# Filler matmuls on the tensor engine at start-up and in the tail, and a new order for the last rstd and mask work on Pool

A Trainium2 kernel in raw Bass, reviewed for correctness before it was run.

## The reference

~~~python
import numpy as np
import jax
import jax.numpy as jnp
def _softmax(x, axis=-1):
    return jax.nn.softmax(x, axis=axis)
def _gelu(x):
    return jax.nn.gelu(x, approximate=True)
def _silu(x):
    return jax.nn.silu(x)
def _sigmoid(x):
    return jax.nn.sigmoid(x)
def _layernorm(x, axis=-1, eps=1e-05):
    m = jnp.mean(x, axis=axis, keepdims=True)
    v = jnp.var(x, axis=axis, keepdims=True)
    return (x - m) / jnp.sqrt(v + eps)
def _scatter_add(tgt, idx, src, axis=0):
    return tgt.at[idx].add(src)
def _segment_sum(src, seg, n):
    return jax.ops.segment_sum(src, seg, n)
kernel_name = 'mk_seq_postln_d1_jaxref_r8_d03870'
def setup_inputs(seed: int=0):
    np.random.seed(seed)
    _w = jnp.asarray
    def _L0_attn_setup():
        import jax, jax.numpy as jnp
        import numpy as np
        import math
        D_MODEL = 128
        NUM_HEADS = 16
        HEAD = D_MODEL // NUM_HEADS
        EPS = 1e-05
        def _layernorm(x, w, b):
            mean = jnp.mean(x, axis=-1, keepdims=True)
            var = jnp.var(x, axis=-1, keepdims=True)
            return (x - mean) * w / jnp.sqrt(var + EPS) + b
        key = jax.random.key(seed)
        ks = jax.random.split(key, 5)
        x = jax.random.normal(ks[0], (2, 256, D_MODEL), dtype=jnp.float32)
        wq = jax.random.uniform(ks[1], (NUM_HEADS, D_MODEL, HEAD), dtype=jnp.float32) * 0.02
        wk = jax.random.uniform(ks[2], (NUM_HEADS, D_MODEL, HEAD), dtype=jnp.float32) * 0.02
        wv = jax.random.uniform(ks[3], (NUM_HEADS, D_MODEL, HEAD), dtype=jnp.float32) * 0.02
        wo = jax.random.uniform(ks[4], (D_MODEL, D_MODEL), dtype=jnp.float32) * 0.02
        ln_w = jnp.ones((D_MODEL,), dtype=jnp.float32)
        ln_b = jnp.zeros((D_MODEL,), dtype=jnp.float32)
        return {'x': x, 'ln_w': ln_w, 'ln_b': ln_b, 'wq': wq, 'wk': wk, 'wv': wv, 'wo': wo}
    _L0_attn_in = _L0_attn_setup()
    def _L0_ffn_setup():
        import jax, jax.numpy as jnp
        import numpy as np
        ALPHA = 1.0
        key = jax.random.key(seed)
        ks = jax.random.split(key, 7)
        B, S, IN, OUT = (8, 1024, 128, 128)
        RANK, DDIM, UDIM = (4, 100, 50)
        return {'hidden_states': jax.random.normal(ks[0], (B, S, IN), dtype=jnp.float32), 'W': jax.random.normal(ks[1], (OUT, IN), dtype=jnp.float32) * 0.02, 'b': jax.random.normal(ks[2], (OUT,), dtype=jnp.float32) * 0.02, 'lora_down': jax.random.normal(ks[3], (RANK, DDIM), dtype=jnp.float32) * 0.1, 'lora_up': jax.random.normal(ks[4], (UDIM, RANK), dtype=jnp.float32) * 0.1, 'down_aux': jax.random.normal(ks[5], (DDIM, IN), dtype=jnp.float32) * 0.03, 'up_aux': jax.random.normal(ks[6], (OUT, UDIM), dtype=jnp.float32) * 0.03}
    _L0_ffn_in = _L0_ffn_setup()
    _d = {'L0_attn_x': _L0_attn_in['x'], 'L0_attn_ln_w': _L0_attn_in['ln_w'], 'L0_attn_ln_b': _L0_attn_in['ln_b'], 'L0_attn_wq': _L0_attn_in['wq'], 'L0_attn_wk': _L0_attn_in['wk'], 'L0_attn_wv': _L0_attn_in['wv'], 'L0_attn_wo': _L0_attn_in['wo'], 'L0_ffn_W': _L0_ffn_in['W'], 'L0_ffn_b': _L0_ffn_in['b'], 'L0_ffn_lora_down': _L0_ffn_in['lora_down'], 'L0_ffn_lora_up': _L0_ffn_in['lora_up'], 'L0_ffn_down_aux': _L0_ffn_in['down_aux'], 'L0_ffn_up_aux': _L0_ffn_in['up_aux']}
    _x0 = _d['L0_attn_x']
    _d['L0_attn_x'] = jax.random.normal(jax.random.fold_in(jax.random.key(seed), 1), (32, 256, 128), dtype=_x0.dtype)
    del _x0
    return _d
def reference(L0_attn_x, L0_attn_ln_w, L0_attn_ln_b, L0_attn_wq, L0_attn_wk, L0_attn_wv, L0_attn_wo, L0_ffn_W, L0_ffn_b, L0_ffn_lora_down, L0_ffn_lora_up, L0_ffn_down_aux, L0_ffn_up_aux):
    def _L0_attn_ref(x, ln_w, ln_b, wq, wk, wv, wo):
        import jax, jax.numpy as jnp
        import numpy as np
        import math
        D_MODEL = 128
        NUM_HEADS = 16
        HEAD = D_MODEL // NUM_HEADS
        EPS = 1e-05
        def _layernorm(x, w, b):
            mean = jnp.mean(x, axis=-1, keepdims=True)
            var = jnp.var(x, axis=-1, keepdims=True)
            return (x - mean) * w / jnp.sqrt(var + EPS) + b
        y = _layernorm(x, ln_w, ln_b)
        seq_len = y.shape[-2]
        q = jnp.einsum('bsd,hde->bhse', y, wq)
        k = jnp.einsum('bsd,hde->bhse', y, wk)
        v = jnp.einsum('bsd,hde->bhse', y, wv)
        scores = jnp.einsum('bhse,bhte->bhst', q, k) / math.sqrt(HEAD)
        causal = jnp.triu(jnp.full((seq_len, seq_len), -jnp.inf, dtype=scores.dtype), k=1)
        scores = scores + causal
        weights = jax.nn.softmax(scores, axis=-1)
        attn = jnp.einsum('bhst,bhte->bshe', weights, v)
        attn = attn.reshape(*attn.shape[:-2], -1)
        out = attn @ wo
        return out + x
    def _L0_ffn_ref(hidden_states, W, b, lora_down, lora_up, down_aux, up_aux):
        import jax, jax.numpy as jnp
        import numpy as np
        ALPHA = 1.0
        lilora_weight = up_aux @ (lora_up @ (lora_down @ down_aux))
        base = jnp.einsum('bsi,oi->bso', hidden_states, W) + b
        delta = jnp.einsum('bsi,oi->bso', hidden_states, lilora_weight)
        return base + ALPHA * delta
    x = L0_attn_x
    x = _layernorm(x + _L0_attn_ref(x, L0_attn_ln_w, L0_attn_ln_b, L0_attn_wq, L0_attn_wk, L0_attn_wv, L0_attn_wo), axis=-1)
    x = _layernorm(x + _L0_ffn_ref(x, L0_ffn_W, L0_ffn_b, L0_ffn_lora_down, L0_ffn_lora_up, L0_ffn_down_aux, L0_ffn_up_aux), axis=-1)
    return x
_drawn_inputs = setup_inputs
def setup_inputs(seed=0):
    import zlib
    import numpy as np
    out = dict(_drawn_inputs(seed))
    spreads = {'L0_attn_ln_w': (1.0, 0.6), 'L0_attn_ln_b': (0.0, 0.8)}
    factors = {'L0_attn_wq': 8.0,
     'L0_attn_wk': 8.0,
     'L0_attn_wv': 8.0,
     'L0_attn_wo': 8.0,
     'L0_ffn_b': 8.553,
     'L0_ffn_lora_down': 3.965,
     'L0_ffn_lora_up': 4.372,
     'L0_ffn_down_aux': 3.672,
     'L0_ffn_up_aux': 4.074}
    for name, (base, spread) in spreads.items():
        noise = np.random.default_rng([zlib.crc32(name.encode()), seed]).standard_normal(out[name].shape)
        drawn = base * np.exp(spread * noise) if base else spread * noise
        out[name] = jnp.asarray(drawn.astype(out[name].dtype))
    for name, factor in factors.items():
        out[name] = (out[name] * factor).astype(out[name].dtype)
    return out
~~~

## The kernel before

This version passed the check below.

Parts that the change does not touch are left out, as marked.

~~~python
from contextlib import ExitStack
import concourse.bass as bass
from concourse import mybir
F32 = mybir.dt.float32
BF16 = mybir.dt.bfloat16
ALU = mybir.AluOpType
ACT = mybir.ActivationFunctionType
AX = mybir.AxisListType
P = 128
BATCHES, SEQ, D = 32, 256, 128
HEADS = 16
HD = D // HEADS
NB = SEQ // P
PARTS = 3
PART_ROWS = PARTS * HD
SPLIT_ROWS = PARTS * PART_ROWS
MAX_PARTS = 2
SCORE_ROWS = SPLIT_ROWS + MAX_PARTS
GROUP = 4
GROUPS = HEADS // GROUP
HALF = HEADS // 2
HALVES = HEADS // HALF
VW = P // GROUP
SUB = VW // 2
VBLOCK = VW + SUB
PW = SEQ + P
EPS = 1e-5
SCALE = float(HD) ** -0.5
RING = 4
STEP_FROM, LOOP_FROM, LOOP_TO, STEP_TO = 2, 8, 28, 29
RANK, DDIM, UDIM = 4, 100, 50
NORMS = 3
Q_SCALE = 2.0 ** -72
RUN = 3
Q_MASK = [2.0 ** 70, 2.0 ** -5, 2.0 ** -80]
K_MASK = [0.0, -(2.0 ** -94), -(2.0 ** -19)]
K_AFTER = -(2.0 ** 56)
UNITS = 12
SCORE_BANKS = 3
SCORE_BANK = [0, 1, 2] * 4 + [0, 1, 2, 1]
# ... lines 41 to 45 left out
def head(slot):
    return slot // HALF * HALF + 2 * (slot % GROUP) + slot % HALF // GROUP
class Iteration:
    def __init__(self, eng, base, u, cache):
# ... lines 50 to 79 left out
def build(nc, x, ln_w, ln_b, wq, wk, wv, wo, w_t, bias, down_t, up_t, down_aux, up_aux_t, out):
    with ExitStack() as ctx:
        def sb(name, shape, dt=F32):
            return ctx.enter_context(nc.sbuf_tensor(name, shape, dt))
        def sem(name):
            return ctx.enter_context(nc.semaphore(name))
        def sems(name, n):
            return [sem(f"{name}{i}") for i in range(n)]
        def bank(name):
            return ctx.enter_context(nc.psum_tensor(name, [P, 512], F32))
        max_bank = [bank(f"max_bank{i}") for i in range(2)]
        score_bank = [bank(f"score_bank{i}") for i in range(SCORE_BANKS)]
        pv_bank = bank("pv_bank")
        bank6 = bank("bank6")
        bank7 = bank("bank7")
        ident = sb("ident", [P, P])
        center = sb("center", [P, P])
        ident_b = sb("ident_b", [P, P], BF16)
        mask_q, mask_k = sb("mask_q", [P, P], BF16), sb("mask_k", [P, P], BF16)
        ones_row, warm = sb("ones_row", [1, P]), sb("warm", [1, P])
# ... lines 100 to 138 left out
        q_rows = nc.dram_tensor("q_rows", [(PART_ROWS + MAX_PARTS) * HEADS, SEQ], BF16).ap()
        k_rows = nc.dram_tensor("k_rows", [(2 * PARTS - 1) * P, SEQ], BF16).ap()
# ... lines 141 to 169 left out
        s_lstat, s_lmv = sem("last_stats"), sem("last_mean_var")
        s_lve, s_lrs = sem("last_variance_plus_eps"), sem("last_rstd")
        first_weights = [(lnw_s, ln_w), (lnb_s, ln_b), (wq_s, wq), (wk_s, wk)]
        weights = [(wv_s, wv), (wo_s, wo), (w_raw, w_t), (bias_row, bias), (down_s, down_t), (up_s, up_t),
                   (daux_s, down_aux), (uaux_s, up_aux_t)]
        N_W1, N_W = 16 * len(first_weights), 16 * len(weights)
        N_CONST = 7
        N_MASKS = 4 + 2 * RUN
        EXPAND = 16 * 2 * PARTS
        STORES = 16 * 2
        MAX_ROWS = 16 * MAX_PARTS
# ... lines 181 to 186 left out
        Z_AT, F_AT = -6, -7
# ... lines 188 to 314 left out
        def _(pool):
            pool.memset(ident[:, :], 0.0).then_inc(s_const, 1)
            pool.memset(ident_b[:, :], 0.0).then_inc(s_const, 1)
            pool.memset(center[:, :], -1.0 / D).then_inc(s_const, 1)
            pool.memset(power[:, :], -0.5).then_inc(s_const, 1)
            pool.wait_ge(s_const, 4)
            for m, fill in ((ident, 1.0), (ident_b, 1.0), (center, 1.0 - 1.0 / D)):
                pool.affine_select(out=m[:, :], in_=m[:, :], compare_op=ALU.not_equal, fill=fill,
                                   base=0, pattern=[[-1, P]], channel_multiplier=1).then_inc(s_const, 1)
# ... lines 324 to 381 left out
            def mask(it, o, group):
                pool.wait_ge(s_exp[GROUP * group + GROUP - 1], it.done(o))
                if not it.static:
                    alone(pool, "pool")
                t = probs[:, GROUP * group:GROUP * group + GROUP, :].rearrange("p h (c s) -> p (h c) s", s=SEQ)[:, :, 0:P]
                pool.affine_select(out=t, in_=t, compare_op=ALU.is_ge, fill=0.0, base=0,
                                   pattern=[[0, GROUP * NB], [1, P]], channel_multiplier=-1)\
                    .then_inc(s_mask[group], 1)
            def last_rstd(nth, o, of_f):
                k, turn = (2, o - F_AT) if of_f else (1, o - Z_AT)
                p, c = turn % 2, slice(k * NB, k * NB + NB)
                pool.wait_ge(s_lmv, nth)
                pool.tensor_scalar(ve[:, c], mv[p][:, c, 1:2].rearrange("p n o -> p (n o)"), EPS, None, ALU.add)\
                    .then_inc(s_lve, 1)
                pool.wait_ge(s_lve, nth)
                pool.tensor_tensor(rs[p][:, c], ve[:, c], power[:, c], ALU.pow).then_inc(s_lrs, 1)
            def mask_last_heads(first, n):
                pool.wait_ge(s_exp[first + n - 1], BATCHES)
                t = probs[:, first:first + n, :].rearrange("p h (c s) -> p (h c) s", s=SEQ)[:, :, 0:P]
                pool.affine_select(out=t, in_=t, compare_op=ALU.is_ge, fill=0.0, base=0,
                                   pattern=[[0, n * NB], [1, P]], channel_multiplier=-1)\
                    .then_inc(s_mask[GROUPS - 1], 1)
            def first(at):
                rstd(at, 0)
                fill_v(0)
                make_masks()
                rstd(at, 1)
                normalize_x(at, 1)
                fill_v(1)
                rstd(at, 2)
                normalize_x(at, 2)
                fill_v(2)
                third_parts(at, 1)
                rstd(at, 3)
                normalize_x(at, 3)
                split_maxima(at, 0)
                third_parts(at, 2)
                rstd(at, 4)
                fill_v(3)
                normalize_x(at, 4)
                mask(at, 0, 0)
                mask(at, 0, 1)
                split_maxima(at, 1)
                third_parts(at, 3)
                mask(at, 0, 2)
                mask(at, 0, 3)
                mask(at, 1, 0)
                rstd(at, 5)
                mask(at, 1, 1)
                split_maxima(at, 2)
                third_parts(at, 4)
                mask(at, 1, 2)
                normalize_x(at, 5)
            def step(it):
                if it.runs(-1):
                    mask(it, -1, 3)
                if it.runs(0):
                    mask(it, 0, 0)
                    mask(it, 0, 1)
                if it.runs(1):
                    split_maxima(it, 1)
                if it.runs(3):
                    third_parts(it, 3)
                if norms(it, 4):
                    rstd(it, 4)
                if it.runs(4):
                    normalize_x(it, 4)
                if it.runs(0):
                    mask(it, 0, 2)
            def last(at):
                mask(at, 29, 0)
                mask(at, 28, 3)
                split_maxima(at, 30)
                mask(at, 29, 1)
                rstd(at, 33)
                mask(at, 29, 2)
                mask(at, 29, 3)
                mask(at, 30, 0)
                mask(at, 30, 1)
                split_maxima(at, 31)
                rstd(at, 34)
                mask(at, 30, 2)
                mask(at, 30, 3)
                mask(at, 31, 0)
                rstd(at, 35)
                mask(at, 31, 1)
                mask(at, 31, 2)
                last_rstd(1, 29, True)
                mask_last_heads(HEADS - GROUP, GROUP - 1)
                mask_last_heads(HEADS - 1, 1)
                last_rstd(2, 30, False)
                last_rstd(3, 30, True)
                last_rstd(4, 31, False)
                last_rstd(5, 31, True)
            iterate(pool, first, step, last)
        @block.scalar
        def _(act):
            def exp(it, o, h):
                act.wait_ge(s_score[h], it.done(o))
                if h % GROUP == 0 and (it.static or h in (8,)):
                    act.wait_ge(s_pv[h // GROUP], it.done(o - 1))
                act.activation(probs[:, h, 0:PW], score_bank[SCORE_BANK[h]][:, 0:PW], ACT.Exp, scale=SCALE / Q_SCALE)\
                    .then_inc(s_exp[h], 1)
            def copy_maxT(it, o):
                act.wait_ge(s_mTp, it.done(o))
                if it.static:
                    act.wait_ge(s_mrow, it.done(o - 1, MAX_ROWS))
                act.activation(mT[:, :], bank6[:, :].bitcast(BF16)[0:MAX_PARTS * HEADS, 0:SEQ], ACT.Copy)\
                    .then_inc(s_mT, 1)
            def copy_pv(it, o, half):
                act.wait_ge(s_pv[2 * half + 1], it.done(o))
                if it.static:
                    act.wait_ge(s_ot[half], it.done(o - 1))
                act.activation(pv_s[half][:, :], pv_bank[:, 0:SEQ], ACT.Copy).then_inc(s_pvs[half], 1)
            def first_parts(it, o):
                act.wait_ge(s_qk, it.done(o))
                act.wait_ge(s_q_stored, it.done(o - 1, 16))
                act.wait_ge(s_stored, it.done(o - 1, STORES))
                act.activation(parts[:, 0, :, :], bank6[:, :].rearrange("p (a s) -> p a s", a=2), ACT.Copy)\
                    .then_inc(s_p1, 1)
            def second_parts(it, o):
                act.wait_ge(s_rest, it.done(o))
                act.activation(parts[:, 1, :, :], rest[:, :, :], ACT.Copy).then_inc(s_p2, 1)
            def copy_v(it, o):
                act.wait_ge(s_v, it.done(o))
                if it.static:
                    act.wait_ge(s_vfill, 2 * min(RING, it.base + o + 1))
                    act.wait_ge(s_pv[GROUPS - 1], it.done(o - RING))
                act.activation(v_ext[it.ring(o)][:, :, :, SUB:SUB + HD],
                               bank7[:, 0:SEQ].rearrange("p (n h e) -> p n h e", n=NB, h=HEADS), ACT.Copy)\
                    .then_inc(s_vx, 1)
            def scale_yT(it, o):
                act.wait_ge(s_xT, it.done(o))
                if it.static:
                    act.wait_ge(s_w1, N_W1)
                    act.wait_ge(s_v, it.done(o - 1))
                act.activation(yT[:, :], bank6[:, 0:SEQ], ACT.Identity, bias=lnb_s[:, :], scale=lnw_s[:, :])\
                    .then_inc(s_yT, 1)
            def copy_attnT(it, o):
                act.wait_ge(s_aT, it.done(o))
                if it.static:
                    act.wait_ge(s_wo, it.done(o - 1))
                act.activation(attnT[:, :], bank7[:, 0:SEQ], ACT.Copy).then_inc(s_aTs, 1)
            def copy_zT(it, o):
                act.wait_ge(s_zT, it.done(o))
                if it.static:
                    act.wait_ge(s_ff, it.done(o - 1))
                act.activation(zT[:, :], bank6[:, 0:SEQ], ACT.Copy).then_inc(s_zTs, 1)
            def normalize_f(it, o, *made):
                act.wait_ge(*(made or (s_rs, turns(it, o - F_AT))))
                act.wait_ge(s_st, it.done(o - 2, 16))
                r = rs[it.parity(o - F_AT)]
                for n in range(NB):
                    ins = act.activation(y[it.parity(o)][:, n, :], f[it.parity(o)][:, n, :], ACT.Copy,
                                         scale=r[:, 2 * NB + n:2 * NB + n + 1])
                ins.then_inc(s_y, 1)
            def first(at):
                scale_yT(at, 0)
                first_parts(at, 0)
                copy_v(at, 0)
                second_parts(at, 0)
                scale_yT(at, 1)
                first_parts(at, 1)
                second_parts(at, 1)
                scale_yT(at, 2)
                copy_v(at, 1)
                first_parts(at, 2)
                copy_v(at, 2)
                second_parts(at, 2)
                copy_maxT(at, 0)
                scale_yT(at, 3)
                exp(at, 0, 0)
                exp(at, 0, 1)
                exp(at, 0, 2)
                exp(at, 0, 3)
                exp(at, 0, 4)
# ... lines 558 to 721 left out
        def _(dve):
# ... lines 723 to 750 left out
            def fill_queries(slot):
                dve.wait_ge(s_mask_made, N_MASKS)
                dve.tensor_copy(qx[slot][64:P, :, :].rearrange("p h (n s) -> p (h n) s", s=P),
                                mask_q[64:P, :].rearrange("p (o s) -> p o s", o=1).to_broadcast([64, HEADS * NB, P]))\
                    .then_inc(s_slot[slot], 1)
            def fill_keys(slot):
                dve.wait_ge(s_mask_made, N_MASKS)
                dve.tensor_copy(kx[slot][64:P, :, :].rearrange("p h (n s) -> p (h n) s", s=P),
                                mask_k[64:P, :].rearrange("p (o s) -> p o s", o=1).to_broadcast([64, HEADS * NB, P]))\
                    .then_inc(s_slot[slot], 1)
            def normalize_x(it, o):
# ... lines 762 to 829 left out
            def row_max(it, o, unit):
# ... lines 831 to 835 left out
                if kind == 0:
                    to, of = m[:, 0, quad * GROUP:quad * GROUP + GROUP], b[:, :].rearrange("p (h s) -> p h s", s=P)
                else:
                    h = quad * GROUP + 2 * (kind - 1)
                    to, of = m[:, 1, h:h + 2], b[:, :].rearrange("p (h s) -> p h s", s=SEQ)
                dve.tensor_reduce(to, of, AX.X, ALU.max).then_inc(s_mread[unit], 1)
# ... lines 842 to 852 left out
            def divide(it, o, half, bank=bank7):
# ... lines 854 to 858 left out
                dve.tensor_tensor(attn[:, :, half * HALF * HD:(half + 1) * HALF * HD].rearrange("p n (c e) -> p n c e", c=HALF),
                                  pvT(bank)[:, :, :, 0:HD],
                                  rden[half][:, :, :].rearrange("p n (c o) -> p n c o", o=1).to_broadcast([P, NB, HALF, HD]),
                                  ALU.mult).then_inc(s_norm[half], 1)
            def residual(it, o):
# ... lines 864 to 1009 left out
            def last(at):
# ... lines 1011 to 1044 left out
                normalize_f(at, 28)
                last_norm(1, 29, True)
                residual(at, 30)
                reciprocals(at, 31, 0, max_bank[0])
                divide(at, 31, 0, max_bank[0])
                last_norm(2, 30, False)
                reciprocals(at, 31, 1, score_bank[0])
                divide(at, 31, 1, score_bank[0])
                scale_ff(at, 30, max_bank[1], (s_lrs, 2))
                last_norm(3, 30, True)
                residual(at, 31)
                last_norm(4, 31, False)
                scale_ff(at, 31, max_bank[0], (s_lrs, 4))
                last_norm(5, 31, True)
                normalize_f(at, 31, s_lrs, 5)
            iterate(dve, first, step, last)
        @block.tensor
        def _(pe):
            def low_rank(stage):
                if stage == 0:
                    pe.wait_ge(s_ones, 1)
                    pe.wait_ge(s_w, N_W)
                    pe.matmul(pv_bank[:, 0:D], bias_row[:, :], ones_row[:, :], start=True, stop=True)
                    ins = pe.matmul(pv_bank[0:RANK, D:2 * D], down_s[:, :], daux_s[:, :], start=True, stop=True)
                elif stage == 1:
                    pe.wait_ge(s_lowc, 1)
                    ins = pe.matmul(pv_bank[0:UDIM, 0:D], up_s[:, :], low1[:, :], start=True, stop=True)
                elif stage == 2:
                    pe.wait_ge(s_lowc, 2)
                    ins = pe.matmul(pv_bank[:, 0:D], low2[:, :], uaux_s[:, :], start=True, stop=True)
                elif stage == 3:
                    pe.wait_ge(s_lowc, 4)
                    pe.matmul(pv_bank[:, D:2 * D], bias_t[:, :], center[:, :], start=True, stop=True)
                    ins = pe.matmul(pv_bank[:, 0:D], wi_s[:, :], center[:, :], start=True, stop=True)
                else:
                    pe.wait_ge(s_lowc, 5)
                    ins = pe.matmul(pv_bank[:, 0:D], wc_s[:, :], center[:, :], start=True, stop=True)
                ins.then_inc(s_low, 1)
            def bank_free(it, *users):
# ... lines 1084 to 1087 left out
            def max_scores(it, o, unit):
# ... lines 1089 to 1091 left out
                    pe.wait_ge(s_expand[unit // (UNITS // HALVES)], it.done(o, EXPAND))
                pe.wait_ge(s_mread[(unit - 2) % UNITS], it.done(o if unit >= 2 else o - 1))
                b = max_bank[unit % 2]
                if kind == 0:
                    for g in range(GROUP):
                        h = quad * GROUP + g
                        ins = pe.matmul(b[:, g * P:g * P + P], q[:, h, 0:P], k[:, h, 0:P], start=True, stop=True)
                else:
                    for g in range(2):
                        h = quad * GROUP + 2 * (kind - 1) + g
                        pe.matmul(b[:, g * SEQ:g * SEQ + P], q[:, h, P:SEQ], k[:, h, P:SEQ], start=True, stop=True)
                        ins = pe.matmul(b[:, g * SEQ + P:g * SEQ + SEQ], q[0:SCORE_ROWS, h, P:SEQ],
                                        k[0:SCORE_ROWS, h, 0:P], start=True, stop=True)
                ins.then_inc(s_mscore[unit], 1)
            def scores(it, o, h):
                q, k, i = qx[it.ring(o)], kx[it.ring(o)], head(h)
                if h == 0:
                    pe.wait_ge(s_mrow, it.done(o, MAX_ROWS))
                last = last_in_bank(h)
                if it.static or h > 0:
                    pe.wait_ge(s_exp[last % HEADS], it.done(o if last >= 0 else o - 1))
                b = score_bank[SCORE_BANK[h]]
                pe.matmul(b[:, 0:SEQ], k[0:SCORE_ROWS, i, 0:P], q[0:SCORE_ROWS, i, :], start=True, stop=True)
                pe.matmul(b[:, SEQ:PW], k[0:SCORE_ROWS, i, P:SEQ], q[0:SCORE_ROWS, i, P:SEQ],
                          start=True, stop=True).then_inc(s_score[h], 1)
            def pv(it, o, group):
                r, sub = it.ring(o), group % 2
                pe.wait_ge(s_mask[group], it.done(o))
                if it.static:
                    if it.base + o == 0:
                        pe.wait_ge(s_lowc, 6)
                    if group == 0:
                        pe.wait_ge(s_vx, it.done(o))
                    if sub == 0:
                        pe.wait_ge(s_pvs[1 - group // 2], it.done(o - 1 + group // 2))
                window = slice(0, VW) if sub else slice(SUB, SUB + VW)
                for n in range(NB):
                    for g in range(GROUP):
                        h = GROUP * group + g
                        ins = pe.matmul(pv_bank[VW * g:VW * g + VW, n * P:SEQ], v_ext[r][:, n, head(h), window],
                                        probs[:, h, 0:SEQ] if n == 0 else probs[:, h, SEQ:PW],
                                        start=(n == 0 and sub == 0), stop=(n == NB - 1 and sub == 1),
                                        skip_group_check=True)
                ins.then_inc(s_pv[group], 1)
            def transpose2(to, source, signal):
                for n in range(NB):
                    ins = pe.transpose(to[:, n * P:n * P + P], source(n), ident[:, :])
                ins.then_inc(signal, 1)
            def linear(to, source, weight, signal):
                for n in range(NB):
                    ins = pe.matmul(to[:, n * D:n * D + D], source[:, n * P:n * P + P], weight[:, :],
                                    start=True, stop=True)
                ins.then_inc(signal, 1)
            def pv_last_heads(first, n):
                pe.wait_ge(s_mask[GROUPS - 1], BATCHES + (first + n == HEADS))
                window = slice(0, VW)
                for b in range(NB):
                    for h in range(first, first + n):
                        g = h % GROUP
                        ins = pe.matmul(pv_bank[VW * g:VW * g + VW, b * P:SEQ], v_ext[(BATCHES - 1) % RING][:, b, head(h), window],
                                        probs[:, h, 0:SEQ] if b == 0 else probs[:, h, SEQ:PW],
                                        start=False, stop=b == NB - 1, skip_group_check=True)
                if first + n == HEADS:
                    ins.then_inc(s_pv[GROUPS - 1], 1)
            def pv_transpose(it, o, half, bank=bank7):
                if it.static or half in ():
                    pe.wait_ge(s_pvs[half], it.done(o))
                transpose2(bank, lambda n: pv_s[half][:, n * P:n * P + P], s_ot[half])
            def attn_transpose(it, o):
                if it.static:
                    pe.wait_ge(s_norm[0], it.done(o))
                if it.static:
                    pe.wait_ge(s_norm[1], it.done(o))
                transpose2(bank7, lambda n: attn[:, n, :], s_aT)
            def project(it, o):
                pe.wait_ge(s_aTs, it.done(o))
                linear(bank7, attnT, wo_s, s_wo)
            def z_transpose(it, o):
                if it.static:
                    pe.wait_ge(s_z, it.done(o))
                transpose2(bank6, lambda n: z[:, n, :], s_zT)
            def feed_forward(it, o, bank=bank7):
                if it.static:
                    pe.wait_ge(s_zTs, it.done(o))
                linear(bank, zT, wf_s, s_ff)
            def x_transpose(it, o):
                pe.wait_ge(s_xhat, it.done(o))
                transpose2(bank6, lambda n: xhat[:, n, :], s_xT)
            def queries_keys(it, o):
                if it.static:
                    pe.wait_ge(s_wqt, 1)
                if it.static:
                    pe.wait_ge(s_yT, it.done(o))
                pe.matmul(bank6[:, 0:SEQ], wq_t[:, :], yT[:, :], start=True, stop=True)
                pe.matmul(bank6[:, SEQ:2 * SEQ], wk_s[:, :], yT[:, :], start=True, stop=True).then_inc(s_qk, 1)
            def values(it, o):
                if it.static:
                    pe.wait_ge(s_w, N_W)
                    pe.wait_ge(s_yT, it.done(o))
                linear(bank7, yT, wv_s, s_v)
            def max_transpose(it, o):
                pe.wait_ge(s_mp2, it.done(o))
                for n in range(NB):
                    ins = pe.transpose(bank6[:, :].bitcast(BF16)[:, n * P:n * P + P], mpart[:, n, :], ident_b[:, :])
                ins.then_inc(s_mTp, 1)
            def first(at):
                low_rank(0)
                x_transpose(at, 0)
                pe.wait_ge(s_yT, at.done(0))
                queries_keys(at, 0)
                values(at, 0)
                pe.wait_ge(s_rest, at.done(0))
                x_transpose(at, 1)
                pe.wait_ge(s_yT, at.done(1))
                queries_keys(at, 1)
                max_scores(at, 0, 0)
                max_scores(at, 0, 1)
                pe.wait_ge(s_rest, at.done(1))
                x_transpose(at, 2)
                max_scores(at, 0, 2)
                max_scores(at, 0, 3)
                low_rank(1)
                max_scores(at, 0, 4)
                max_scores(at, 0, 5)
                low_rank(2)
                max_scores(at, 0, 6)
                max_scores(at, 0, 7)
                max_scores(at, 0, 8)
                pe.wait_ge(s_vx, at.done(0))
                values(at, 1)
                max_scores(at, 0, 9)
                max_scores(at, 0, 10)
                pe.wait_ge(s_yT, at.done(2))
                queries_keys(at, 2)
                max_scores(at, 0, 11)
                pe.wait_ge(s_vx, at.done(1))
                values(at, 2)
                max_scores(at, 1, 0)
                max_scores(at, 1, 1)
                pe.wait_ge(s_rest, at.done(2))
                max_transpose(at, 0)
                low_rank(3)
                max_scores(at, 1, 2)
                max_scores(at, 1, 3)
                pe.wait_ge(s_mT, at.done(0))
                x_transpose(at, 3)
                max_scores(at, 1, 4)
                pe.wait_ge(s_yT, at.done(3))
                queries_keys(at, 3)
                scores(at, 0, 0)
                max_scores(at, 1, 5)
                scores(at, 0, 1)
                max_scores(at, 1, 6)
                scores(at, 0, 2)
                scores(at, 0, 3)
                scores(at, 0, 4)
                max_scores(at, 1, 7)
                scores(at, 0, 5)
                low_rank(4)
                max_scores(at, 1, 8)
                scores(at, 0, 6)
                scores(at, 0, 7)
                max_scores(at, 1, 9)
                scores(at, 0, 8)
                pe.wait_ge(s_vx, at.done(2))
                values(at, 3)
                max_scores(at, 1, 10)
                scores(at, 0, 9)
                max_scores(at, 1, 11)
                scores(at, 0, 10)
                pv(at, 0, 0)
                pv(at, 0, 1)
                max_scores(at, 2, 0)
                pe.wait_ge(s_rest, at.done(3))
                max_transpose(at, 1)
                scores(at, 0, 11)
                max_scores(at, 2, 1)
                scores(at, 0, 12)
                max_scores(at, 2, 2)
                scores(at, 0, 13)
                pe.wait_ge(s_mT, at.done(1))
                x_transpose(at, 4)
                scores(at, 0, 14)
                max_scores(at, 2, 3)
                max_scores(at, 2, 4)
                scores(at, 0, 15)
                pe.wait_ge(s_yT, at.done(4))
                queries_keys(at, 4)
                pe.wait_ge(s_vx, at.done(3))
                pv_transpose(at, 0, 0)
                scores(at, 1, 0)
                max_scores(at, 2, 5)
                scores(at, 1, 1)
                scores(at, 1, 2)
                max_scores(at, 2, 6)
                scores(at, 1, 3)
                scores(at, 1, 4)
                max_scores(at, 2, 7)
                scores(at, 1, 5)
                max_scores(at, 2, 8)
                pv(at, 0, 2)
# ... lines 1293 to 1460 left out
            def last(at):
# ... lines 1462 to 1477 left out
                scores(at, 29, 12)
                scores(at, 29, 13)
                max_scores(at, 31, 4)
                scores(at, 29, 14)
                pe.wait_ge(s_aTs, at.done(28))
                feed_forward(at, 27)
                scores(at, 30, 0)
                max_scores(at, 31, 5)
                scores(at, 29, 15)
                max_scores(at, 31, 6)
                pv(at, 29, 1)
                scores(at, 30, 1)
                scores(at, 30, 2)
                pe.wait_ge(s_f, at.done(27))
                project(at, 28)
                max_scores(at, 31, 7)
                scores(at, 30, 3)
                scores(at, 30, 4)
                max_scores(at, 31, 8)
                pe.wait_ge(s_mT, at.done(30))
                z_transpose(at, 28)
                scores(at, 30, 5)
                max_scores(at, 31, 9)
                scores(at, 30, 6)
                pv(at, 29, 2)
                scores(at, 30, 7)
                max_scores(at, 31, 10)
                scores(at, 30, 8)
                max_scores(at, 31, 11)
                scores(at, 30, 9)
                pe.wait_ge(s_z, at.done(28))
                pv_transpose(at, 29, 0)
                scores(at, 30, 10)
                scores(at, 30, 11)
                pv(at, 29, 3)
                scores(at, 30, 12)
                scores(at, 30, 13)
                pe.wait_ge(s_zTs, at.done(28))
                max_transpose(at, 31)
                scores(at, 30, 14)
                pe.wait_ge(s_norm[0], at.done(29))
                pv_transpose(at, 29, 1)
                pv(at, 30, 0)
                pe.wait_ge(s_norm[1], at.done(29))
                feed_forward(at, 28)
                scores(at, 30, 15)
                pv(at, 30, 1)
                pe.wait_ge(s_f, at.done(28))
                attn_transpose(at, 29)
                scores(at, 31, 0)
                scores(at, 31, 1)
                scores(at, 31, 2)
                pe.wait_ge(s_aTs, at.done(29))
                project(at, 29)
                scores(at, 31, 3)
                scores(at, 31, 4)
                pv(at, 30, 2)
                scores(at, 31, 5)
                scores(at, 31, 6)
                scores(at, 31, 7)
                pe.wait_ge(s_z, at.done(29))
                pv_transpose(at, 30, 0)
                pv(at, 30, 3)
                pe.wait_ge(s_mT, at.done(31))
                z_transpose(at, 29)
                scores(at, 31, 8)
                scores(at, 31, 9)
                scores(at, 31, 10)
                pe.wait_ge(s_norm[0], at.done(30))
                pv_transpose(at, 30, 1)
                pv(at, 31, 0)
                scores(at, 31, 11)
                scores(at, 31, 12)
                pe.wait_ge(s_mread[11], BATCHES)
                feed_forward(at, 29, max_bank[1])
                scores(at, 31, 13)
                scores(at, 31, 14)
                pe.wait_ge(s_norm[1], at.done(30))
                attn_transpose(at, 30)
                pv(at, 31, 1)
                scores(at, 31, 15)
                project(at, 30)
                pv(at, 31, 2)
                pe.wait_ge(s_mread[10], BATCHES)
                pv_transpose(at, 31, 0, max_bank[0])
                pv_last_heads(HEADS - GROUP, GROUP - 1)
                pv_last_heads(HEADS - 1, 1)
                pe.wait_ge(s_zTs, at.done(29))
                z_transpose(at, 30)
                pe.wait_ge(s_exp[12], BATCHES)
                pv_transpose(at, 31, 1, score_bank[0])
                pe.wait_ge(s_f, at.done(29))
                feed_forward(at, 30, max_bank[1])
                pe.wait_ge(s_z, at.done(30))
                attn_transpose(at, 31)
                project(at, 31)
                pe.wait_ge(s_zTs, at.done(30))
                z_transpose(at, 31)
                pe.wait_ge(s_norm[0], at.done(31))
                feed_forward(at, 31, max_bank[0])
            pe.wait_ge(s_const, N_CONST)
            iterate(pe, first, step, last)
def kernel(**inputs):
    import numpy as np
    import concourse.bacc as bacc
    from concourse.bass_utils import run_bass_kernel_spmd
    def of(name):
        return np.asarray(inputs[name])
    def heads_inner(w):
        return w.transpose(1, 2, 0).reshape(D, D)
    arrays = {
        "x": of("L0_attn_x"),
        "ln_w": of("L0_attn_ln_w").reshape(D, 1),
        "ln_b": of("L0_attn_ln_b").reshape(D, 1),
        "wq": heads_inner(of("L0_attn_wq")),
        "wk": heads_inner(of("L0_attn_wk")),
        "wv": of("L0_attn_wv").transpose(1, 0, 2).reshape(D, D),
        "wo": of("L0_attn_wo"),
        "w_t": of("L0_ffn_W").T,
        "bias": of("L0_ffn_b").reshape(1, D),
        "down_t": of("L0_ffn_lora_down").T,
        "up_t": of("L0_ffn_lora_up").T,
        "down_aux": of("L0_ffn_down_aux"),
        "up_aux_t": of("L0_ffn_up_aux").T,
    }
    arrays = {f"in_{k}": np.ascontiguousarray(a) for k, a in arrays.items()}
    nc = bacc.Bacc("TRN2", target_bir_lowering=False, num_devices=1)
    args = [nc.dram_tensor(k, a.shape, mybir.dt.from_np(a.dtype), kind="ExternalInput").ap() for k, a in arrays.items()]
    out = nc.dram_tensor("out", (BATCHES, SEQ, D), F32, kind="ExternalOutput").ap()
    build(nc, *args, out)
    r = run_bass_kernel_spmd(nc, [arrays], core_ids=[0])
    return r.results[0]["out"]
~~~

## The change

The change keeps the PE array active during its waits, so that its clock does not fall back at the start and in the tail of the kernel. A helper, `keep_busy(n)`, issues n identity matmuls of 512 columns into `score_bank[1]`, and nobody reads the result. On Pool, `last_rstd(1, 29, True)` moves behind the two `mask_last_heads` calls, so that the masks which gate the last PV matmuls are made sooner.

~~~diff
--- before.py
+++ after.py
@@ -465,11 +465,11 @@
                 mask(at, 31, 0)
                 rstd(at, 35)
                 mask(at, 31, 1)
                 mask(at, 31, 2)
-                last_rstd(1, 29, True)
                 mask_last_heads(HEADS - GROUP, GROUP - 1)
                 mask_last_heads(HEADS - 1, 1)
+                last_rstd(1, 29, True)
                 last_rstd(2, 30, False)
                 last_rstd(3, 30, True)
                 last_rstd(4, 31, False)
                 last_rstd(5, 31, True)
@@ -1173,8 +1173,13 @@
             def feed_forward(it, o, bank=bank7):
                 if it.static:
                     pe.wait_ge(s_zTs, it.done(o))
                 linear(bank, zT, wf_s, s_ff)
+            def keep_busy(n):
+                for _ in range(n):
+                    pe.matmul(score_bank[1][:, :], ident_b[:, :],
+                              ident_b[:, :].rearrange("p (o s) -> p o s", o=1).to_broadcast([P, GROUP, P]),
+                              start=True, stop=True)
             def x_transpose(it, o):
                 pe.wait_ge(s_xhat, it.done(o))
                 transpose2(bank6, lambda n: xhat[:, n, :], s_xT)
             def queries_keys(it, o):
@@ -1196,15 +1201,19 @@
                 ins.then_inc(s_mTp, 1)
             def first(at):
                 low_rank(0)
                 x_transpose(at, 0)
+                keep_busy(2)
                 pe.wait_ge(s_yT, at.done(0))
                 queries_keys(at, 0)
                 values(at, 0)
+                keep_busy(4)
                 pe.wait_ge(s_rest, at.done(0))
                 x_transpose(at, 1)
+                keep_busy(2)
                 pe.wait_ge(s_yT, at.done(1))
                 queries_keys(at, 1)
+                keep_busy(22)
                 max_scores(at, 0, 0)
                 max_scores(at, 0, 1)
                 pe.wait_ge(s_rest, at.done(1))
                 x_transpose(at, 2)
@@ -1559,8 +1568,9 @@
                 project(at, 30)
                 pv(at, 31, 2)
                 pe.wait_ge(s_mread[10], BATCHES)
                 pv_transpose(at, 31, 0, max_bank[0])
+                keep_busy(2)
                 pv_last_heads(HEADS - GROUP, GROUP - 1)
                 pv_last_heads(HEADS - 1, 1)
                 pe.wait_ge(s_zTs, at.done(29))
                 z_transpose(at, 30)
@@ -1569,11 +1579,14 @@
                 pe.wait_ge(s_f, at.done(29))
                 feed_forward(at, 30, max_bank[1])
                 pe.wait_ge(s_z, at.done(30))
                 attn_transpose(at, 31)
+                keep_busy(2)
                 project(at, 31)
+                keep_busy(2)
                 pe.wait_ge(s_zTs, at.done(30))
                 z_transpose(at, 31)
+                keep_busy(3)
                 pe.wait_ge(s_norm[0], at.done(31))
                 feed_forward(at, 31, max_bank[0])
             pe.wait_ge(s_const, N_CONST)
             iterate(pe, first, step, last)
~~~

## The check

The check is the build for the chip, then a run in the instruction-level simulator with its race detector on. The run must end, and the outputs must be finite and agree with the reference within bounds. The ways it can end:

A. it passes
B. a data race: two accesses to the same memory (SBUF, PSUM or DRAM) that nothing orders, a PSUM bank conflict among them
C. a semaphore race: a wait that different increments can meet, or an increment or clear that is not ordered with a wait and can change what the wait sees
D. deadlock or hang: instructions wait on each other for ever, whether the build finds the cycle, the simulator stops, or the run times out
E. NaN or inf turns up in an output or on the way
F. wrong values: finite, but they differ from the reference by more than the check allows
G. a read of memory that was never written or still holds another tile's data, or an access out of bounds
H. the build refuses the kernel: no space, an operand or instruction that the hardware rules do not allow, or a check of the builder such as low-precision accumulation
I. the chip stops the program with an error

## The review, before the run

**Tail: `score_bank[1]` (highest risk).** `keep_busy` writes all 512 columns of this bank and contains no wait. `SCORE_BANK` gives bank 1 to slots 1, 4, 7, 10, 13 and 15. The last writer before the tail fillers is `scores(at, 31, 15)`. Its reader is `exp(at, 31, 15)` on ScalarE, which reads `score_bank[1][:, 0:PW]` and signals `s_exp[15]`.

The first tail call follows `pv_transpose(at, 31, 0, max_bank[0])` and precedes `pv_last_heads`. These are the PE waits from `scores(31, 15)` up to that call:
- `scores(31, 15)` waits for the previous user of the bank, slot 13, assuming the hidden `last_in_bank` does what its name says.
- `project(30)` waits for `s_aTs`, from `copy_attnT(30)`.
- `pv(31, 2)` waits for `s_mask[2]`. Pool made that mask after `s_exp[11]`. It also waits for `s_pvs[0]` at 32, from `copy_pv(31, 0)`.
- `pv_transpose(31, 0)` waits for `s_pvs[0]` again and for `s_mread[10]`, which belongs to DVE and `max_bank[0]`.

None of these names `s_exp[15]`. The first wait that implies it is in `pv_last_heads(HEADS - 1, 1)`, where `s_mask[3]` must reach 33, and that comes after the fillers. Only an indirect order could save the call: ScalarE would have to issue `copy_pv(31, 0)` after `exp(31, 15)`.

That part of the ScalarE stream is not shown, but readiness points the other way. `pv(31, 1)`, which feeds that copy, is issued on PE before `scores(31, 15)`. A filler is also useful here only if PE reaches this point before the masks of slots 12 to 14 are done, so `exp(31, 15)` may still be running.

If the copy comes first, a PE write and a ScalarE read of one bank are unordered. The Trainium skill's PSUM page says that such a pair on one bank and quadrant is a collision. The neighbouring code does guard its reuse: `pe.wait_ge(s_exp[12], BATCHES)` stands before `score_bank[0]` is reused. The fillers have no such line for `s_exp[15]`.

**Later tail calls.** They follow `pv_last_heads(HEADS - 1, 1)`, so `s_mask[3]` at 33 already implies `s_exp[15]`. Safe.

**Start-up calls.** All 30 fillers come before `scores(at, 0, 1)`, the first use of bank 1 visible in the PE stream. PE then overwrites columns 0:384 with `start=True`, in order on the same engine. Safe.

**Operands.** `ident_b` is complete before any filler: `pe.wait_ge(s_const, N_CONST)` waits for 4 memsets and 3 selects, which is 7. The stationary operand is 128×128 bf16, the moving operand is 4×128 = 512 columns by a zero-step broadcast, and the output is 512 fp32, exactly one bank. A 2-D output against a 3-D moving operand is a small build risk. The values are finite.

**Accumulation.** The PV group that is open in `pv_bank` lies in another bank, so `start=True` in the filler does not clear its bits.

**Pool order.** `s_mask[3]` still reaches 32 and then 33. The order among the `last_rstd` calls is unchanged, so the counts of `s_lmv`, `s_lve` and `s_lrs` still match. `last_norm(2)` writes columns 2:4 of `mv[0]`, while `last_rstd(1)` reads columns 4:6. `last_norm(5)` reuses columns 4:6 only after `scale_ff(31)` has waited for `s_lrs` at 4.

A deadlock would need ScalarE to wait for `s_lrs` at 1, in `normalize_f(29)`, before `exp(31, 15)`. That is unlikely, but the lines are hidden.

**Semaphores.** The fillers increment nothing, so no count moves.

**Least trust:** `keep_busy(2)` directly before `pv_last_heads(HEADS - GROUP, GROUP - 1)`.

Chances: A 31%, B 56%, C 1%, D 5%, E 1%, F 1%, G 1%, H 3%, I 1%.

Forecast: B.

## The result

The version failed with a data race.

~~~text
PsumBankConflict: PSUM bank conflict (core 0): PE WRITE(score_bank1) and the earlier Activation READ(score_bank1) both use PSUM bank 3, partitions 0-31, and nothing orders them: the earlier instruction is Activation instruction #856 and engine PE is only synchronized with Activation instructions through #855. Two engines may not access one 2048-byte PSUM bank within the same 32-partition quadrant at the same time, reads included and whether or not their bytes overlap (here partitions 0-127 on Activation and 0-127 on PE): the bank is one single-ported RAM per partition and the hardware does not arbitrate. On trn2 the NEFF runs to completion and NRT reports TRAINIUM_NC_ERROR_TYPE_PSUM_COLLISION (NRT_EXEC_COMPLETED_WITH_ERR, code 1004), a colliding read can return corrupted data and a colliding Activation or DVE write is mostly dropped; measured for every pairing of a PE write, an Activation read or write and a DVE read or write in one block, clean across quadrants and across banks. Order the two with a semaphore wait, or put them on different banks. (neuron-cc's scheduler fences such pairs, in a pass concourse does not run; Tile serializes the accesses to each PSUM bank.)
Prior Instruction I-2423 : ACT Activation wait:S[scores_in_bank_h15]>=32 out=[dt.float32@probs_set+7680:[[8192, 128], [1, 384]]] in=[dt.float32@score_bank1_set:[[512, 128], [1, 384]], 0, 1669608681642596200000, 0] func=ActivationFunctionType.Exp  update:S[exp_of_h15]++1
Current Instruction I-6719 :  PE Matmult out=[dt.float32@score_bank1_set:[[512, 128], [1, 512]]] in=[dt.bfloat16@ident_b_set:[[128, 128], [0, 4], [1, 128]], dt.bfloat16@ident_b_set:[[128, 128], [1, 128]]] start_tensor_calc=True stop_tensor_calc=True tile_size=(128, 128) tile_position=(0, 0) 
~~~

## The repair

A later version passed the same check. Against the failing version:

~~~diff
--- before.py
+++ after.py
@@ -1563,19 +1563,18 @@
                 scores(at, 31, 14)
                 pe.wait_ge(s_norm[1], at.done(30))
                 attn_transpose(at, 30)
                 pv(at, 31, 1)
                 scores(at, 31, 15)
                 project(at, 30)
                 pv(at, 31, 2)
                 pe.wait_ge(s_mread[10], BATCHES)
                 pv_transpose(at, 31, 0, max_bank[0])
-                keep_busy(2)
                 pv_last_heads(HEADS - GROUP, GROUP - 1)
                 pv_last_heads(HEADS - 1, 1)
                 pe.wait_ge(s_zTs, at.done(29))
                 z_transpose(at, 30)
                 pe.wait_ge(s_exp[12], BATCHES)
                 pv_transpose(at, 31, 1, score_bank[0])
                 pe.wait_ge(s_f, at.done(29))
                 feed_forward(at, 30, max_bank[1])
                 pe.wait_ge(s_z, at.done(30))
~~~

## Why

**The lines at fault.** `keep_busy` writes all 512 columns of `score_bank[1]` and contains no wait. The first tail call, `keep_busy(2)`, stands after `pv_transpose(at, 31, 0, max_bank[0])` and before `pv_last_heads(HEADS - GROUP, GROUP - 1)`. At that point the bank still holds the scores of slot 15.

**The earlier instruction.** The message names an Exp on ScalarE that waits for `S[scores_in_bank_h15]>=32` and updates `S[exp_of_h15]`. That is `exp(at, 31, 15)`: `SCORE_BANK[15]` is 1, and 32 is the count of the last of 32 batches. It reads columns 0 to 383. The two `max_bank` tensors take banks 0 and 1 and the three score banks take 2, 3 and 4, so `score_bank[1]` is the bank 3 of the message.

**The later instruction.** It is a PE matmul of `ident_b` against `ident_b` with a zero-step dimension of 4, so it is a filler. The start-up fillers cannot follow this Exp. The other tail calls follow `pv_last_heads(HEADS - 1, 1)`, which orders them behind the Exp. Only the first tail call remains.

**Why nothing orders them.** On the lines shown, two signals follow from the end of `exp(at, 31, 15)` and could carry it to PE: `s_exp[15]` itself, and Pool's last mask.
- Pool runs `mask_last_heads(HEADS - GROUP, GROUP - 1)` after `s_exp[14]`, and `s_mask[3]` reaches 32.
- Pool runs `mask_last_heads(HEADS - 1, 1)` after `s_exp[15]`, and `s_mask[3]` reaches 33.
- PE waits for 33 only in `pv_last_heads(HEADS - 1, 1)`, which comes after the fillers.

The waits between `scores(at, 31, 15)` and the fillers are for other signals. `project` waits for `s_aTs`, and `pv(at, 31, 2)` and `pv_transpose` wait for `s_pvs[0]`; the latter comes from a ScalarE copy and helps only if that copy was issued after the Exp. The message says they were not enough: PE is synchronized with ScalarE through #855, and the Exp is #856, the very next instruction.

**The repair.** It deletes that one `keep_busy(2)` and nothing else, and the version passes. This is a cure. The bank has no PE write between `scores(at, 31, 15)` and the wait for `s_mask[3]` at 33.

The remaining tail calls, after `attn_transpose(at, 31)`, `project(at, 31)` and `z_transpose(at, 31)`, keep writing the same bank. They pass because that wait already covers the Exp. The start-up calls also stay and pass.

The new position of `last_rstd(1, 29, True)` on Pool stays in the repaired version and has nothing to do with the fault. The same holds for the shape and dtype of the filler.

**Another repair (not run).** `pe.wait_ge(s_exp[15], BATCHES)` before the fillers would order them, but PE would then idle until that Exp has ended, in the gap that they were to fill. Moving them between the two `pv_last_heads` calls would not be enough on the lines shown, because 32 on `s_mask[3]` covers the Exps only up to slot 14.

**Not settled.** The lines that place `exp(at, 31, 15)` in the ScalarE stream are left out, so which instruction #855 is stays open. No run shows what the fillers gain.

## On a chip

Yes, it would do harm if the two overlap: the Trainium skill's PSUM page states that a TensorE write and a ScalarE read in one bank and quadrant at the same time raise a collision error, with a completed run of status 1004, and mostly corrupt the read. From the code, the filler also overwrites the 384 columns that the Exp reads, so a filler that came first would feed it identity values times a scale of about 1.67e21, and the ones would overflow (not run).

## The review in hindsight

The review was right, and it named the exact call. The deciding step was to list every PE wait between `scores(at, 31, 15)` and the filler, and to find that "None of these names `s_exp[15]`." It then found the first wait that does imply it, `s_mask[3]` at 33, and saw that the fillers stand before it.

It did not stop at the missing direct wait. It asked whether a ScalarE copy that PE does wait for could order the Exp by program order, and used the PE issue order to judge that unlikely. The message bears this out: PE was synchronized exactly up to the ScalarE instruction before the Exp.

Its clearance of the later tail calls and of the start-up calls was also right, since the repair keeps them all. The same goes for the Pool reordering. The chance left for a pass came from the hidden ScalarE order, which the lines shown could not close.

## What to carry to other kernels

A dummy matmul whose result nobody reads still writes a real bank, so treat it as a new user of that bank. At every call, name for each other engine its last read or write of that bank and the wait, placed before the call, that implies this access has finished; check also that later accesses from other engines wait for the dummy. A wait on an earlier instruction of the reader's engine, such as #855 here, does not cover the next one. The same helper can be safe at one call and racing at another, so check each call separately.
